# A change to a kernel

A Trainium2 kernel in raw Bass. Each change is traced through the code before it is run; then its result is given, and at the end why.

## The inputs

From the reference program:

~~~python
kernel_name = 'mk_rec_standalone_d1_rec_r8_f6c60e'
_drawn_inputs = setup_inputs
def setup_inputs(seed: int=0):
    np.random.seed(seed)
    _w = jnp.asarray
    def _rec_inputs():
        import jax
        import jax.numpy as jnp
        _rk = jax.random.key(seed)
        r_x = -0.000520686 + 1.00062 * jax.random.normal(jax.random.fold_in(_rk, 1), (512, 32, 32), jnp.float32)
        return r_x
    r_x = _rec_inputs()
    def _L0_rec_setup():
        import jax, jax.numpy as jnp
        import numpy as np
        def _cin(x, Ws, bs):
            B, F, D = x.shape
            h = x
            directs = []
            n_layers = len(Ws)
            for i, (W, b) in enumerate(zip(Ws, bs)):
                O = W.shape[0]
                H = h.shape[1]
                z = jnp.einsum('bhd,bmd,ohm->bod', h, x, W.reshape(O, H, F))
                z = jax.nn.relu(z + b[None, :, None])
                if i < n_layers - 1:
                    half = O // 2
                    h, direct = (z[:, :half, :], z[:, half:, :])
                else:
                    direct = z
                directs.append(direct)
            out = jnp.concatenate(directs, axis=1)
            return jnp.sum(out, axis=-1)
        key = jax.random.key(seed)
        ks = jax.random.split(key, 4)
        B, F, D = (256, 32, 32)
        x = jax.random.normal(ks[0], (B, F, D), dtype=jnp.float32)
        W0 = jax.random.normal(ks[1], (128, 32 * F), dtype=jnp.float32) * 0.05
        W1 = jax.random.normal(ks[2], (128, 64 * F), dtype=jnp.float32) * 0.05
        W2 = jax.random.normal(ks[3], (1, 64 * F), dtype=jnp.float32) * 0.05
        return {'x': x, 'W0': W0, 'b0': jnp.zeros((128,), jnp.float32), 'W1': W1, 'b1': jnp.zeros((128,), jnp.float32), 'W2': W2, 'b2': jnp.zeros((1,), jnp.float32)}
    _L0_rec_all = _L0_rec_setup()
    _L0_rec_in = {k: v for k, v in _L0_rec_all.items() if k in ('W0', 'b0', 'W1', 'b1', 'W2', 'b2')}
    del _L0_rec_all
    return {'r_x': r_x, 'L0_rec_W0': _L0_rec_in['W0'], 'L0_rec_b0': _L0_rec_in['b0'], 'L0_rec_W1': _L0_rec_in['W1'], 'L0_rec_b1': _L0_rec_in['b1'], 'L0_rec_W2': _L0_rec_in['W2'], 'L0_rec_b2': _L0_rec_in['b2']}
def setup_inputs(seed=0):
    import zlib
    import numpy as np
    out = dict(_drawn_inputs(seed))
    spreads = {'L0_rec_b0': (0.0, 0.1), 'L0_rec_b1': (0.0, 0.1)}
    factors = {}
    for name, (base, spread) in spreads.items():
        noise = np.random.default_rng([zlib.crc32(name.encode()), seed]).standard_normal(out[name].shape)
        drawn = base * np.exp(spread * noise) if base else spread * noise
        out[name] = jnp.asarray(drawn.astype(out[name].dtype))
    for name, factor in factors.items():
        out[name] = (out[name] * factor).astype(out[name].dtype)
    return out
~~~

## The kernel

This version passes the check below.

~~~python
from contextlib import ExitStack
import concourse.bass as bass
from concourse import mybir
F32 = mybir.dt.float32
F32R = mybir.dt.float32r
BF16 = mybir.dt.bfloat16
ALU = mybir.AluOpType
ACT = mybir.ActivationFunctionType
AX_X = mybir.AxisListType.X
P = 128
FIELDS = 32
D = 32
CHUNK = 512
PAIR = 2 * CHUNK
HALF = 64
T0 = 5
T1 = 16
SLOTS = T0 + T1
SYM_ROWS = 16 * FIELDS + FIELDS // 2
PARTS = 3
RING = 7
AHEAD = 4
GROUP = 4
LO_ON_VECTOR = (1, 4, 7, 9, 14, 16, 19)
LO_LAG = 2
B_PAIR = PAIR // D
LAYER2_TILE = 5
BLOCKS = PAIR // P
Q = PAIR // 4
STACKED = T0 - 1
PARTS_AT = {T0 + 5 * g + 2 * step: (step, g + 1) for g in range(3) for step in range(PARTS)}
CUTS = {T0 + 5 * g + 2 * step + 1: (step, g + 1) for g in range(3) for step in range(PARTS - 1)}
def count_lo(k, on_vector, first=0):
    return sum((s in LO_ON_VECTOR) == on_vector for s in range(first, k + 1))
class Slot:
    def __init__(self, i, k, last=False):
        first = T0 if last else 0
        self.k, self.i = k, i
        self.layer1 = k >= T0
        self.pair = i if self.layer1 else i + 1
        self.tile = k - T0 if self.layer1 else k
        self.before = T0 + SLOTS * i + (k - first)
        self.done = self.before + 1
        self.ring = (T0 + (SLOTS * i if last else 0) + k - first) % RING
        if self.layer1 and self.tile < 2:
            self.spread_free = None if isinstance(i, int) and i == 0 else self.before - 1 - (T0 - first)
        else:
            self.spread_free = self.before - 1
        self.on_vector = k in LO_ON_VECTOR
        self.stacked = k == STACKED
        self.lo = (count_lo(T0 - 1, self.on_vector) + count_lo(SLOTS - 1, self.on_vector) * i
                   + count_lo(k, self.on_vector, first))
class FirstSlot(Slot):
    def __init__(self, k):
        self.k, self.layer1, self.pair, self.tile = k, False, 0, k
        self.before, self.done = k, k + 1
        self.ring = k % RING
        self.on_vector = k in LO_ON_VECTOR
        self.stacked = k == STACKED
        self.lo = count_lo(k, self.on_vector)
def cin_kernel(nc, x, x_wrapped, x_cols, w0_straight, w0_mirrored, b0, w1, b1, w2, b2, sel, ident, pick_b, out):
    n_cols = x.shape[1]
    pairs = n_cols // PAIR
    last = pairs - 1
    q_cols = n_cols // 4
    group_cols = GROUP * Q
    samples = n_cols // D
    with ExitStack() as ctx:
        def sb(name, shape, dt=F32):
            return ctx.enter_context(nc.sbuf_tensor(name, shape, dt))
        def psum(name, shape):
            return ctx.enter_context(nc.psum_tensor(name, shape, F32))
        def sem(name):
            return ctx.enter_context(nc.semaphore(name))
        w0a = sb("w0a", [P, T0, P])
        w0b = sb("w0b", [P, T0, P])
        w1s = sb("w1s", [P, T1, P])
        w0_hi = sb("w0_hi", [P, T0, P], F32R)
        w0_lo = sb("w0_lo", [P, STACKED, P], F32R)
        w1_hi = sb("w1_hi", [P, T1, P], F32R)
        w1_lo = sb("w1_lo", [P, T1, P], F32R)
        w2s = sb("w2s", [HALF, FIELDS])
        b0s = sb("b0s", [P, 1])
        b1s = sb("b1s", [P, 1])
        b2s = sb("b2s", [P, 1])
        sels = sb("sels", [PARTS * FIELDS, T1, P], BF16)
        idents = sb("idents", [P, P])
        pick_bs = sb("pick_bs", [P, 4])
        xq = sb("xq", [P, 2, group_cols])
        xq_parts = sb("xq_parts", [P, PARTS, group_cols], BF16)
        xp = sb("xp", [PARTS * FIELDS, PAIR], BF16)
        x4 = sb("x4", [P, PAIR])
        x_shifted = sb("x_shifted", [P, T0, PAIR])
        xt = sb("xt", [P, n_cols // P * FIELDS])
        prod = sb("prod", [P, RING, PAIR])
        hi = sb("hi", [P, RING, PAIR], F32R)
        lo = sb("lo", [P, RING, PAIR], F32R)
        h1 = sb("h1", [P, PAIR])
        h2 = sb("h2", [HALF, PAIR])
        direct = sb("direct", [P, PAIR])
        sums = sb("sums", [P, samples + B_PAIR])
        v = sb("v", [P, BLOCKS * FIELDS])
        z2_in = sb("z2_in", [P, BLOCKS * pairs])
        z2 = sb("z2", [P, BLOCKS * pairs])
        res = sb("res", [P, 4, P + 1])
        xe = psum("xe", [P, 2, 2, CHUNK])
        acc0 = psum("acc0", [P, 2, CHUNK])
        acc1 = psum("acc1", [P, 2, CHUNK])
        parts_dram = nc.dram_tensor("parts_scratch", (P, PARTS, q_cols), BF16, kind="Internal").ap()
        x_shifted_zeroed = sem("x_shifted_zeroed")
        w0_loaded = sem("w0_loaded")
        w1_loaded = sem("w1_loaded")
        small_loaded = sem("small_loaded")
        final_loaded = sem("final_loaded")
        w0_summed = sem("w0_summed")
        w_hi_ready = sem("w_hi_ready")
        w_lo_ready = sem("w_lo_ready")
        xq_loaded = [sem(f"xq_loaded{place}") for place in range(2)]
        part_ready = sem("part_ready")
        rest_ready = sem("rest_ready")
        parts_stored = sem("parts_stored")
        xp_loaded = sem("xp_loaded")
        layer0_loaded = sem("layer0_loaded")
        xt_loaded = sem("xt_loaded")
        xe_ready = sem("xe_ready")
        prod_ready = sem("prod_ready")
        hi_ready = sem("hi_ready")
        lo_vector_ready = sem("lo_vector_ready")
        lo_pool_ready = sem("lo_pool_ready")
        slot_done = sem("slot_done")
        h1_ready = sem("h1_ready")
        direct0_ready = sem("direct0_ready")
        direct1_ready = sem("direct1_ready")
        h2_ready = sem("h2_ready")
        direct_summed = sem("direct_summed")
        u_ready = sem("u_ready")
        v_ready = sem("v_ready")
        z2_summed = sem("z2_summed")
        z2_ready = sem("z2_ready")
        turned = sem("turned")
        z2_final = sem("z2_final")
        res_ready = sem("res_ready")
        stored = sem("stored")
        block = ctx.enter_context(nc.Block())
        x_q = x.rearrange("m (q j i) -> j m q i", j=4, i=Q)
        parts_q = parts_dram.rearrange("(j m) r n -> r m j n", j=4)
        n_groups = pairs // GROUP
        layer0_dmas = 4 + 4 + 3
        @block.sync
        def _(sp):
            def load_xq(g):
                if g >= 2:
                    sp.wait_ge(part_ready, PARTS * (g - 1))
                for j in range(4):
                    sp.dma_start(xq[j * FIELDS:(j + 1) * FIELDS, g % 2, :].rearrange("p (q i) -> p q i", i=Q),
                                 x_q[j][:, g * GROUP:(g + 1) * GROUP, :]).then_inc(xq_loaded[g % 2], 16)
            def load_parts(q):
                for r in range(PARTS):
                    sp.dma_start(xp[r * FIELDS:(r + 1) * FIELDS, :].rearrange("p (j i) -> p j i", i=Q),
                                 parts_q[r][:, :, bass.ds(q * Q, Q)]).then_inc(xp_loaded, 16)
            def load_layer0(q):
                cols = bass.ds(q * PAIR, PAIR)
                for j in range(4):
                    rows = slice(j * FIELDS, (j + 1) * FIELDS)
                    sp.dma_start(x4[rows, :], x[:, cols]).then_inc(layer0_loaded, 16)
                    for_tiles = bass.AP(x_wrapped.tensor, j * n_cols, [[n_cols, FIELDS], [4 * n_cols, STACKED], [1, n_cols]])
                    sp.dma_start(x_shifted[rows, 0:STACKED, :], for_tiles[:, :, cols]).then_inc(layer0_loaded, 16)
                    if j < 3:
                        rest = slice(j * FIELDS, j * FIELDS + FIELDS // 2)
                        sp.dma_start(x_shifted[rest, STACKED, :], x[FIELDS // 2:, cols]).then_inc(layer0_loaded, 16)
            sp.wait_ge(x_shifted_zeroed, 1)
            load_layer0(0)
            sp.dma_start(w0a[:, :, :], w0_straight).then_inc(w0_loaded, 16)
            sp.dma_start(w0b[:, :, :], w0_mirrored).then_inc(w0_loaded, 16)
            load_xq(0)
            sp.dma_start(w1s[:, :, :], w1).then_inc(w1_loaded, 16)
            sp.dma_start(b0s[:, :], b0).then_inc(small_loaded, 16)
            sp.dma_start(b1s[:, :], b1).then_inc(small_loaded, 16)
            sp.dma_start(w2s[:, :], w2.rearrange("a (h m) -> (a h) m", m=FIELDS)).then_inc(small_loaded, 16)
            sp.dma_start(b2s[:, :], b2).then_inc(small_loaded, 16)
            sp.dma_start(sels[:, :, :], sel).then_inc(small_loaded, 16)
            sp.wait_ge(parts_stored, 16)
            load_parts(0)
            sp.wait_ge(prod_ready, T0)
            load_layer0(1)
            load_xq(1)
            load_xq(2)
            sp.dma_start(xt[:, :], x_cols).then_inc(xt_loaded, 16)
            sp.dma_start(idents[:, :], ident).then_inc(final_loaded, 16)
            sp.dma_start(pick_bs[:, :], pick_b).then_inc(final_loaded, 16)
            load_xq(3)
            def refill(q):
                sp.wait_ge(prod_ready, T0 + SLOTS * (q - 2) + T0)
                load_layer0(q)
                sp.wait_ge(xe_ready, T1 * (q - 1))
                load_parts(q - 1)
            refill(2)
            sp.wait_ge(parts_stored, 16 * n_groups)
            with sp.Fori(3, pairs) as q:
                refill(q)
            sp.wait_ge(xe_ready, T1 * last)
            load_parts(last)
            sp.wait_ge(res_ready, 9)
            sp.dma_start(out.rearrange("(q r) c -> q r c", r=4), res[:, :, :]).then_inc(stored, 16)
            sp.wait_ge(stored, 16)
        @block.tensor
        def _(pe):
            def spread(slot):
                if slot.tile == 0:
                    pe.wait_ge(xp_loaded, 16 * PARTS * (slot.pair + 1))
                if slot.spread_free is not None:
                    pe.wait_ge(prod_ready, slot.spread_free)
                for c in range(2):
                    mm = pe.matmul(xe[:, slot.tile % 2, c, :], sels[:, slot.tile, :], xp[:, c * CHUNK:(c + 1) * CHUNK],
                                   start=True, stop=True)
                mm.then_inc(xe_ready, 1)
            def contract(slot, c):
                acc = acc1 if slot.layer1 else acc0
                w_hi, w_lo, tiles = (w1_hi, w1_lo, T1) if slot.layer1 else (w0_hi, w0_lo, T0)
                cols = slice(c * CHUNK, (c + 1) * CHUNK)
                if c == 0:
                    pe.wait_ge(hi_ready, slot.done)
                    if slot.stacked:
                        pe.wait_ge(lo_vector_ready if slot.on_vector else lo_pool_ready, slot.lo)
                first, final = slot.tile == 0, slot.tile == tiles - 1
                if slot.stacked:
                    mm = pe.matmul(acc[:, c, :], w_hi[:, slot.tile, :], hi[:, slot.ring, cols], start=False, stop=True)
                    if c == 1:
                        mm.then_inc(slot_done, 1)
                    return
                pe.matmul(acc[:, c, :], w_hi[:, slot.tile, :], hi[:, slot.ring, cols], start=first, stop=False)
                pe.matmul(acc[:, c, :], w_lo[:, slot.tile, :], hi[:, slot.ring, cols], start=False, stop=False)
                if c == 0:
                    pe.wait_ge(lo_vector_ready if slot.on_vector else lo_pool_ready, slot.lo)
                mm = pe.matmul(acc[:, c, :], w_hi[:, slot.tile, :], lo[:, slot.ring, cols], start=False, stop=final)
                if c == 1:
                    mm.then_inc(slot_done, 1)
            def layer2(i, place, free):
                pe.wait_ge(prod_ready, free)
                pe.wait_ge(h2_ready, i + 1)
                for a in range(BLOCKS):
                    mm = pe.matmul(xe[:, place, 0, a * FIELDS:(a + 1) * FIELDS], h2[:, a * P:(a + 1) * P], w2s[:, :],
                                   start=True, stop=True)
                mm.then_inc(u_ready, 1)
            def body(i, is_first=False, is_last=False, before_last=False):
                first_k = T0 if is_last else 0
                slots = [Slot(i, k, is_last) for k in range(first_k, SLOTS)]
                after = [] if is_last else [Slot(i + 1, k, before_last) for k in range(T0 if before_last else 0, SLOTS)]
                ahead = slots[AHEAD:] + after[:AHEAD]
                for n, slot in enumerate(slots):
                    if slot.k == 0:
                        pe.wait_ge(h1_ready, 2 * (i + 1))
                        pe.wait_ge(direct0_ready, i + 1)
                    if slot.k == T0 and not is_first:
                        pe.wait_ge(direct1_ready, i)
                        pe.wait_ge(h2_ready, i)
                    if n < len(ahead) and ahead[n].layer1:
                        if slot.layer1 and slot.tile == LAYER2_TILE + 1 and not is_first:
                            pe.wait_ge(v_ready, i)
                        spread(ahead[n])
                    for c in range(2):
                        contract(slot, c)
                    if slot.layer1 and slot.tile == LAYER2_TILE and not is_first:
                        layer2(i - 1, (slot.tile + 1 + AHEAD) % 2, slot.done + AHEAD - 1)
            pe.wait_ge(w_hi_ready, 1)
            pe.wait_ge(w_lo_ready, 2)
            opening = [FirstSlot(k) for k in range(T0)]
            for slot in opening:
                for c in range(2):
                    contract(slot, c)
            pe.wait_ge(w_hi_ready, 2)
            pe.wait_ge(w_lo_ready, 3)
            pe.wait_ge(small_loaded, 16 * 5)
            body(0, is_first=True)
            with pe.Fori(1, last - 1) as i:
                body(i)
            body(last - 1, before_last=True)
            body(last, is_last=True)
            layer2(last, 0, T0 + SLOTS * last + T1)
            pe.wait_ge(final_loaded, 32)
            pe.wait_ge(direct_summed, pairs + 1)
            for r in range(4):
                if r >= 2:
                    pe.wait_ge(res_ready, 2 * (r - 1))
                for half in range(2):
                    rows = slice(half * HALF, (half + 1) * HALF)
                    start = half * B_PAIR + r
                    mm = pe.transpose((acc0, acc1)[half][:, r % 2, 0:HALF],
                                      sums[rows, start:start + samples - 3:4], idents[rows, rows])
                mm.then_inc(turned, 1)
            pe.wait_ge(z2_ready, 1)
            pe.matmul(xe[:, 1, 0, 0:4], z2[:, :], pick_bs[:, :], start=True, stop=True).then_inc(z2_final, 1)
        @block.vector
        def _(dve):
            dve.memset(x_shifted[:, STACKED, :], 0.0).then_inc(x_shifted_zeroed, 1)
            def cut(step, g):
                dve.wait_ge(part_ready, PARTS * g + step + 1)
                dve.tensor_tensor(xq[:, g % 2, :], xq[:, g % 2, :], xq_parts[:, step, :], ALU.subtract).then_inc(rest_ready, 1)
            dve.wait_ge(w0_loaded, 32)
            dve.tensor_tensor(w0a[:, :, :], w0a[:, :, :], w0b[:, :, :], ALU.add).then_inc(w0_summed, 1)
            dve.wait_ge(w_hi_ready, 1)
            dve.tensor_tensor(w0_lo[:, :, :], w0a[:, 0:STACKED, :], w0_hi[:, 0:STACKED, :].bitcast(F32), ALU.subtract).then_inc(w_lo_ready, 1)
            mid = slice(FIELDS, 2 * FIELDS)
            dve.tensor_tensor(w0_hi[mid, STACKED, :], w0a[mid, STACKED, :], w0_hi[mid, STACKED, :].bitcast(F32),
                              ALU.subtract).then_inc(w_lo_ready, 1)
            def multiply(slot):
                if not isinstance(slot.done, int) or slot.done > RING:
                    dve.wait_ge(slot_done, slot.done - RING)
                if slot.layer1:
                    dve.wait_ge(xe_ready, T1 * slot.pair + slot.tile + 1)
                    spread = xe[:, slot.tile % 2, :, :].rearrange("p c n -> p (c n)")
                    dve.tensor_tensor(prod[:, slot.ring, :], spread, h1[:, :], ALU.mult).then_inc(prod_ready, 1)
                else:
                    dve.tensor_tensor(prod[:, slot.ring, :], x_shifted[:, slot.tile, :], x4[:, :],
                                      ALU.mult).then_inc(prod_ready, 1)
            def make_lo(slot):
                dve.wait_ge(hi_ready, slot.done)
                rows = slice(2 * FIELDS, 3 * FIELDS) if slot.stacked else slice(0, P)
                to = hi if slot.stacked else lo
                dve.tensor_tensor(to[rows, slot.ring, :], prod[rows, slot.ring, :], hi[rows, slot.ring, :].bitcast(F32),
                                  ALU.subtract).then_inc(lo_vector_ready, 1)
            def slots_of(slots, after):
                for n, slot in enumerate(slots):
                    multiply(slot)
                    if n >= LO_LAG and slots[n - LO_LAG].on_vector:
                        make_lo(slots[n - LO_LAG])
                    after(slot)
                for slot in slots[-LO_LAG:]:
                    if slot.on_vector:
                        make_lo(slot)
            def sum_direct(i, rows):
                dve.tensor_reduce(sums[rows, bass.ds(i * B_PAIR, B_PAIR)],
                                  direct[rows, :].rearrange("p (b d) -> p b d", d=D), AX_X, ALU.add).then_inc(direct_summed, 1)
            def layer2(i, place):
                dve.wait_ge(u_ready, i + 1)
                dve.tensor_tensor(v[:, :], xe[:, place, 0, 0:BLOCKS * FIELDS],
                                  xt[:, bass.ds(i * (BLOCKS * FIELDS), BLOCKS * FIELDS)], ALU.mult).then_inc(v_ready, 1)
                dve.wait_ge(v_ready, i + 1)
                dve.tensor_reduce(z2_in[:, bass.ds(i * BLOCKS, BLOCKS)], v[:, :].rearrange("p (a m) -> p a m", m=FIELDS),
                                  AX_X, ALU.add).then_inc(z2_summed, 1)
            def body(i, is_first=False, is_last=False):
                def after(slot):
                    if slot.k == T0 - 1:
                        dve.wait_ge(h1_ready, 2 * (i + 1))
                    if is_first and slot.k in CUTS:
                        cut(*CUTS[slot.k])
                    if slot.layer1 and slot.tile == LAYER2_TILE + AHEAD:
                        dve.wait_ge(direct0_ready, i + 1)
                        if not is_first:
                            dve.wait_ge(direct1_ready, i)
                        sum_direct(i, slice(0, HALF) if is_first else slice(0, P))
                        if not is_first:
                            layer2(i - 1, (slot.tile + 1) % 2)
                if is_last:
                    dve.wait_ge(h1_ready, 2 * (i + 1))
                else:
                    dve.wait_ge(layer0_loaded, 16 * layer0_dmas * (i + 2))
                slots_of([Slot(i, k, is_last) for k in range(T0 if is_last else 0, SLOTS)], after)
            dve.wait_ge(layer0_loaded, 16 * layer0_dmas)
            slots_of([FirstSlot(k) for k in range(T0)], lambda slot: None)
            cut(0, 0)
            dve.wait_ge(w_hi_ready, 2)
            dve.tensor_tensor(w1_lo[:, :, :], w1s[:, :, :], w1_hi[:, :, :].bitcast(F32), ALU.subtract).then_inc(w_lo_ready, 1)
            cut(1, 0)
            body(0, is_first=True)
            dve.wait_ge(xt_loaded, 16)
            with dve.Fori(1, last) as i:
                body(i)
            body(last, is_last=True)
            dve.wait_ge(direct1_ready, pairs)
            sum_direct(pairs, slice(HALF, P))
            layer2(last, 0)
            for r in range(4):
                dve.wait_ge(turned, r + 1)
                for half, acc in enumerate((acc0, acc1)):
                    dve.tensor_copy(res[:, r, half * HALF:(half + 1) * HALF], acc[:, r % 2, 0:HALF]).then_inc(res_ready, 1)
            dve.wait_ge(z2_final, 1)
            dve.tensor_copy(res[:, :, P:P + 1], xe[:, 1, 0, 0:4].rearrange("p (r a) -> p r a", a=1)).then_inc(res_ready, 1)
        @block.gpsimd
        def _(pool):
            def slots_of(slots):
                for slot in slots:
                    if not slot.on_vector:
                        pool.wait_ge(hi_ready, slot.done)
                        pool.tensor_tensor(lo[:, slot.ring, :], prod[:, slot.ring, :], hi[:, slot.ring, :].bitcast(F32),
                                           ALU.subtract).then_inc(lo_pool_ready, 1)
            slots_of([FirstSlot(k) for k in range(T0)])
            with pool.Fori(0, last) as i:
                slots_of([Slot(i, k) for k in range(SLOTS)])
            slots_of([Slot(last, k, True) for k in range(T0, SLOTS)])
        @block.scalar
        def _(act):
            def part(step, g):
                if step:
                    act.wait_ge(rest_ready, step + 2 * g)
                else:
                    act.wait_ge(xq_loaded[g % 2], 64 * (g // 2 + 1))
                    if g:
                        act.wait_ge(parts_stored, 16 * g)
                act.activation(xq_parts[:, step, :], xq[:, g % 2, :], ACT.Copy).then_inc(part_ready, 1)
            def store_parts(g):
                act.wait_ge(part_ready, PARTS * (g + 1))
                act.dma_start(parts_dram[:, :, g * group_cols:(g + 1) * group_cols], xq_parts[:, :, :]).then_inc(parts_stored, 16)
            act.wait_ge(w0_summed, 1)
            act.activation(w0_hi[:, :, :], w0a[:, :, :], ACT.Copy).then_inc(w_hi_ready, 1)
            def make_hi(slot):
                act.wait_ge(prod_ready, slot.done)
                act.activation(hi[:, slot.ring, :], prod[:, slot.ring, :], ACT.Copy).then_inc(hi_ready, 1)
            def leave_layer0(i, done, is_first=False):
                act.wait_ge(slot_done, done)
                if not is_first:
                    act.wait_ge(prod_ready, T0 + SLOTS * i)
                for half in range(2):
                    act.activation(h1[half * HALF:(half + 1) * HALF, :],
                                   acc0[0:HALF, :, :].rearrange("p c n -> p (c n)"), ACT.Relu,
                                   bias=b0s[0:HALF, :]).then_inc(h1_ready, 1)
                if not is_first:
                    act.wait_ge(direct_summed, i)
                act.activation(direct[0:HALF, :], acc0[HALF:P, :, :].rearrange("p c n -> p (c n)"), ACT.Relu,
                               bias=b0s[HALF:P, :]).then_inc(direct0_ready, 1)
            def leave_layer1(i, done):
                act.wait_ge(slot_done, done)
                act.wait_ge(direct_summed, i + 1)
                act.activation(h2[:, :], acc1[0:HALF, :, :].rearrange("p c n -> p (c n)"), ACT.Relu,
                               bias=b1s[0:HALF, :]).then_inc(h2_ready, 1)
                act.activation(direct[HALF:P, :], acc1[HALF:P, :, :].rearrange("p c n -> p (c n)"), ACT.Relu,
                               bias=b1s[HALF:P, :]).then_inc(direct1_ready, 1)
            def body(i, is_first=False, is_last=False):
                leave_layer0(i, T0 if is_first else T0 + SLOTS * (i - 1) + T0, is_first)
                for slot in [Slot(i, k, is_last) for k in range(T0 if is_last else 0, SLOTS)]:
                    make_hi(slot)
                    if not is_first and slot.k == (T0 if is_last else T0 - 2):
                        leave_layer1(i - 1, T0 + SLOTS * i)
                    if is_first and slot.k - 1 in PARTS_AT and PARTS_AT[slot.k - 1][0] == PARTS - 1:
                        store_parts(PARTS_AT[slot.k - 1][1])
                    if is_first and slot.k in PARTS_AT:
                        part(*PARTS_AT[slot.k])
            for k in range(T0):
                make_hi(FirstSlot(k))
                if k == 1:
                    part(0, 0)
            act.wait_ge(w1_loaded, 16)
            act.activation(w1_hi[:, :, :], w1s[:, :, :], ACT.Copy).then_inc(w_hi_ready, 1)
            part(1, 0)
            part(2, 0)
            store_parts(0)
            act.wait_ge(small_loaded, 16 * 5)
            body(0, is_first=True)
            with act.Fori(1, last) as i:
                body(i)
            body(last, is_last=True)
            leave_layer1(last, T0 + SLOTS * last + T1)
            act.wait_ge(z2_summed, pairs)
            act.activation(z2[:, :], z2_in[:, :], ACT.Relu, bias=b2s[:, :]).then_inc(z2_ready, 1)
def kernel(r_x, L0_rec_W0, L0_rec_b0, L0_rec_W1, L0_rec_b1, L0_rec_W2, L0_rec_b2):
    import numpy as np
    import ml_dtypes
    import concourse.bacc as bacc
    from concourse.bass_utils import run_bass_kernel_spmd
    samples, fields, d = r_x.shape
    x = np.ascontiguousarray(np.asarray(r_x).transpose(1, 0, 2)).reshape(fields, samples * d)
    x_cols = np.ascontiguousarray(x.reshape(fields, -1, P).transpose(2, 1, 0)).reshape(P, -1)
    w0 = np.asarray(L0_rec_W0).reshape(P, fields, fields)
    straight = np.zeros((P, T0, P), w0.dtype)
    mirrored = np.zeros((P, T0, P), w0.dtype)
    for s in range(17):
        m = np.arange(fields if s < 16 else fields // 2)
        for copy in range(3 if s == 16 else 1):
            rows = (s % 4 + copy) * fields + m
            straight[rows, s // 4] = w0[:, m, (m + s) % fields].T
            if s:
                mirrored[rows, s // 4] = w0[:, (m + s) % fields, m].T
    w1 = np.asarray(L0_rec_W1).reshape(P, HALF, T1, 2).transpose(3, 1, 2, 0)
    w1 = np.ascontiguousarray(w1).reshape(P, T1, P)
    sel = np.zeros((PARTS, fields, T1, P), np.float32)
    for t in range(T1):
        for half in range(2):
            sel[:, 2 * t + half, t, half * HALF:(half + 1) * HALF] = 1
    sel = sel.reshape(PARTS * fields, T1, P).astype(ml_dtypes.bfloat16)
    ident = np.eye(P, dtype=np.float32)
    pick_b = np.repeat(np.eye(4, dtype=np.float32), d, axis=0)
    arrays = {
        "x": x, "x_wrapped": np.concatenate([x, x[:fields // 2]]), "x_cols": x_cols, "w0_straight": straight, "w0_mirrored": mirrored,
        "b0": np.asarray(L0_rec_b0).reshape(P, 1), "w1": w1, "b1": np.asarray(L0_rec_b1).reshape(P, 1),
        "w2": np.asarray(L0_rec_W2), "b2": np.ascontiguousarray(np.broadcast_to(np.asarray(L0_rec_b2).reshape(1, 1), (P, 1))),
        "sel": sel, "ident": ident, "pick_b": pick_b,
    }
    nc = bacc.Bacc("TRN2", target_bir_lowering=False, num_devices=1)
    ins = {n: nc.dram_tensor(f"in_{n}", v.shape, mybir.dt.from_np(v.dtype), kind="ExternalInput").ap()
           for n, v in arrays.items()}
    out = nc.dram_tensor("out_0", (samples, P + 1), F32, kind="ExternalOutput").ap()
    cin_kernel(nc, *ins.values(), out)
    r = run_bass_kernel_spmd(nc, [{f"in_{n}": v for n, v in arrays.items()}], core_ids=[0])
    return r.results[0]["out_0"]
~~~

## The check

Each version is built for the chip and then run in the instruction-level simulator with its race detector on. The run must end, and the outputs must be finite and agree with the reference within bounds. A version can fail by a data race, a semaphore race, a deadlock, NaN or inf, wrong values, a read of memory that it has not written, or a refusal by the build. The simulator fills memory that was never written with NaN and refuses most reads of bytes that still belong to an earlier tile.

## Change 1, to the kernel above

~~~diff
--- before.py
+++ after.py
@@ -20,7 +20,6 @@
 PARTS = 3
 RING = 7
 AHEAD = 4
-GROUP = 4
 LO_ON_VECTOR = (1, 4, 7, 9, 14, 16, 19)
 LO_LAG = 2
 B_PAIR = PAIR // D
@@ -28,8 +27,10 @@
 BLOCKS = PAIR // P
 Q = PAIR // 4
 STACKED = T0 - 1
-PARTS_AT = {T0 + 5 * g + 2 * step: (step, g + 1) for g in range(3) for step in range(PARTS)}
-CUTS = {T0 + 5 * g + 2 * step + 1: (step, g + 1) for g in range(3) for step in range(PARTS - 1)}
+ROUND_AT = {6: 0, 9: 1, 12: 2}
+REST_AT = {7: 0, 10: 1}
+DIRECT0_AT = 18
+H2_AT, DIRECT1_AT = 3, 4
 def count_lo(k, on_vector, first=0):
     return sum((s in LO_ON_VECTOR) == on_vector for s in range(first, k + 1))
 class Slot:
@@ -63,7 +64,6 @@
     pairs = n_cols // PAIR
     last = pairs - 1
     q_cols = n_cols // 4
-    group_cols = GROUP * Q
     samples = n_cols // D
     with ExitStack() as ctx:
         def sb(name, shape, dt=F32):
@@ -86,8 +86,9 @@
         sels = sb("sels", [PARTS * FIELDS, T1, P], BF16)
         idents = sb("idents", [P, P])
         pick_bs = sb("pick_bs", [P, 4])
-        xq = sb("xq", [P, 2, group_cols])
-        xq_parts = sb("xq_parts", [P, PARTS, group_cols], BF16)
+        xq = sb("xq", [P, Q])
+        xq_parts = sb("xq_parts", [P, PARTS, Q], BF16)
+        x_rest = sb("x_rest", [PARTS * FIELDS, PAIR])
         xp = sb("xp", [PARTS * FIELDS, PAIR], BF16)
         x4 = sb("x4", [P, PAIR])
         x_shifted = sb("x_shifted", [P, T0, PAIR])
@@ -107,15 +108,17 @@
         acc0 = psum("acc0", [P, 2, CHUNK])
         acc1 = psum("acc1", [P, 2, CHUNK])
         parts_dram = nc.dram_tensor("parts_scratch", (P, PARTS, q_cols), BF16, kind="Internal").ap()
-        x_shifted_zeroed = sem("x_shifted_zeroed")
         w0_loaded = sem("w0_loaded")
         w1_loaded = sem("w1_loaded")
         small_loaded = sem("small_loaded")
+        sel_loaded = sem("sel_loaded")
         final_loaded = sem("final_loaded")
         w0_summed = sem("w0_summed")
         w_hi_ready = sem("w_hi_ready")
         w_lo_ready = sem("w_lo_ready")
-        xq_loaded = [sem(f"xq_loaded{place}") for place in range(2)]
+        first_part_ready = sem("first_part_ready")
+        first_rest_ready = sem("first_rest_ready")
+        xq_loaded = sem("xq_loaded")
         part_ready = sem("part_ready")
         rest_ready = sem("rest_ready")
         parts_stored = sem("parts_stored")
@@ -144,70 +147,58 @@
         block = ctx.enter_context(nc.Block())
         x_q = x.rearrange("m (q j i) -> j m q i", j=4, i=Q)
         parts_q = parts_dram.rearrange("(j m) r n -> r m j n", j=4)
-        n_groups = pairs // GROUP
-        layer0_dmas = 4 + 4 + 3
+        layer0_dmas = 1 + 4 + 1
+        x4_source = bass.AP(x.tensor, 0, [[0, 4], [n_cols, FIELDS], [1, n_cols]])
+        last_source = bass.AP(x_wrapped.tensor, FIELDS // 2 * n_cols, [[0, 4], [n_cols, FIELDS], [1, n_cols]])
         @block.sync
         def _(sp):
-            def load_xq(g):
-                if g >= 2:
-                    sp.wait_ge(part_ready, PARTS * (g - 1))
-                for j in range(4):
-                    sp.dma_start(xq[j * FIELDS:(j + 1) * FIELDS, g % 2, :].rearrange("p (q i) -> p q i", i=Q),
-                                 x_q[j][:, g * GROUP:(g + 1) * GROUP, :]).then_inc(xq_loaded[g % 2], 16)
+            def load_xq(q):
+                sp.dma_start(xq[:, :], x_q[:, :, bass.ds(q, 1), :]).then_inc(xq_loaded, 16)
             def load_parts(q):
+                sp.wait_ge(parts_stored, 16 * q)
+                sp.wait_ge(xe_ready, T1 * q)
                 for r in range(PARTS):
                     sp.dma_start(xp[r * FIELDS:(r + 1) * FIELDS, :].rearrange("p (j i) -> p j i", i=Q),
                                  parts_q[r][:, :, bass.ds(q * Q, Q)]).then_inc(xp_loaded, 16)
             def load_layer0(q):
                 cols = bass.ds(q * PAIR, PAIR)
+                sp.dma_start(x4[:, :], x4_source[:, :, cols]).then_inc(layer0_loaded, 16)
                 for j in range(4):
                     rows = slice(j * FIELDS, (j + 1) * FIELDS)
-                    sp.dma_start(x4[rows, :], x[:, cols]).then_inc(layer0_loaded, 16)
                     for_tiles = bass.AP(x_wrapped.tensor, j * n_cols, [[n_cols, FIELDS], [4 * n_cols, STACKED], [1, n_cols]])
                     sp.dma_start(x_shifted[rows, 0:STACKED, :], for_tiles[:, :, cols]).then_inc(layer0_loaded, 16)
-                    if j < 3:
-                        rest = slice(j * FIELDS, j * FIELDS + FIELDS // 2)
-                        sp.dma_start(x_shifted[rest, STACKED, :], x[FIELDS // 2:, cols]).then_inc(layer0_loaded, 16)
-            sp.wait_ge(x_shifted_zeroed, 1)
+                sp.dma_start(x_shifted[:, STACKED, :], last_source[:, :, cols]).then_inc(layer0_loaded, 16)
+            def refill(q):
+                sp.wait_ge(prod_ready, T0 + SLOTS * (q - 2) + T0)
+                load_layer0(q)
+                sp.wait_ge(part_ready, PARTS * (q - 1))
+                load_xq(q)
+                load_parts(q - 1)
             load_layer0(0)
-            sp.dma_start(w0a[:, :, :], w0_straight).then_inc(w0_loaded, 16)
-            sp.dma_start(w0b[:, :, :], w0_mirrored).then_inc(w0_loaded, 16)
-            load_xq(0)
-            sp.dma_start(w1s[:, :, :], w1).then_inc(w1_loaded, 16)
-            sp.dma_start(b0s[:, :], b0).then_inc(small_loaded, 16)
+            load_xq(1)
             sp.dma_start(b1s[:, :], b1).then_inc(small_loaded, 16)
             sp.dma_start(w2s[:, :], w2.rearrange("a (h m) -> (a h) m", m=FIELDS)).then_inc(small_loaded, 16)
             sp.dma_start(b2s[:, :], b2).then_inc(small_loaded, 16)
-            sp.dma_start(sels[:, :, :], sel).then_inc(small_loaded, 16)
-            sp.wait_ge(parts_stored, 16)
-            load_parts(0)
             sp.wait_ge(prod_ready, T0)
+            sp.wait_ge(first_rest_ready, 1)
             load_layer0(1)
-            load_xq(1)
-            load_xq(2)
             sp.dma_start(xt[:, :], x_cols).then_inc(xt_loaded, 16)
             sp.dma_start(idents[:, :], ident).then_inc(final_loaded, 16)
             sp.dma_start(pick_bs[:, :], pick_b).then_inc(final_loaded, 16)
-            load_xq(3)
-            def refill(q):
-                sp.wait_ge(prod_ready, T0 + SLOTS * (q - 2) + T0)
-                load_layer0(q)
-                sp.wait_ge(xe_ready, T1 * (q - 1))
-                load_parts(q - 1)
-            refill(2)
-            sp.wait_ge(parts_stored, 16 * n_groups)
-            with sp.Fori(3, pairs) as q:
+            with sp.Fori(2, pairs) as q:
                 refill(q)
-            sp.wait_ge(xe_ready, T1 * last)
             load_parts(last)
-            sp.wait_ge(res_ready, 9)
+            sp.wait_ge(res_ready, 3)
             sp.dma_start(out.rearrange("(q r) c -> q r c", r=4), res[:, :, :]).then_inc(stored, 16)
             sp.wait_ge(stored, 16)
         @block.tensor
         def _(pe):
             def spread(slot):
                 if slot.tile == 0:
-                    pe.wait_ge(xp_loaded, 16 * PARTS * (slot.pair + 1))
+                    if isinstance(slot.pair, int) and slot.pair == 0:
+                        pe.wait_ge(first_part_ready, 4)
+                    else:
+                        pe.wait_ge(xp_loaded, 16 * PARTS * slot.pair)
                 if slot.spread_free is not None:
                     pe.wait_ge(prod_ready, slot.spread_free)
                 for c in range(2):
@@ -242,6 +233,14 @@
                     mm = pe.matmul(xe[:, place, 0, a * FIELDS:(a + 1) * FIELDS], h2[:, a * P:(a + 1) * P], w2s[:, :],
                                    start=True, stop=True)
                 mm.then_inc(u_ready, 1)
+            def turn(half, summed):
+                pe.wait_ge(direct_summed, summed)
+                rows = slice(half * HALF, (half + 1) * HALF)
+                for r in range(4):
+                    start = half * B_PAIR + r
+                    mm = pe.transpose((acc0, acc1)[half][:, 0, r * HALF:(r + 1) * HALF],
+                                      sums[rows, start:start + samples - 3:4], idents[rows, rows])
+                mm.then_inc(turned, 1)
             def body(i, is_first=False, is_last=False, before_last=False):
                 first_k = T0 if is_last else 0
                 slots = [Slot(i, k, is_last) for k in range(first_k, SLOTS)]
@@ -254,6 +253,8 @@
                     if slot.k == T0 and not is_first:
                         pe.wait_ge(direct1_ready, i)
                         pe.wait_ge(h2_ready, i)
+                    if is_last and slot.k == SLOTS - 1:
+                        turn(0, pairs)
                     if n < len(ahead) and ahead[n].layer1:
                         if slot.layer1 and slot.tile == LAYER2_TILE + 1 and not is_first:
                             pe.wait_ge(v_ready, i)
@@ -268,41 +269,24 @@
             for slot in opening:
                 for c in range(2):
                     contract(slot, c)
-            pe.wait_ge(w_hi_ready, 2)
-            pe.wait_ge(w_lo_ready, 3)
-            pe.wait_ge(small_loaded, 16 * 5)
+            pe.wait_ge(w_hi_ready, 3)
+            pe.wait_ge(w_lo_ready, 4)
+            pe.wait_ge(sel_loaded, 16)
             body(0, is_first=True)
             with pe.Fori(1, last - 1) as i:
                 body(i)
             body(last - 1, before_last=True)
+            pe.wait_ge(final_loaded, 32)
             body(last, is_last=True)
             layer2(last, 0, T0 + SLOTS * last + T1)
-            pe.wait_ge(final_loaded, 32)
-            pe.wait_ge(direct_summed, pairs + 1)
-            for r in range(4):
-                if r >= 2:
-                    pe.wait_ge(res_ready, 2 * (r - 1))
-                for half in range(2):
-                    rows = slice(half * HALF, (half + 1) * HALF)
-                    start = half * B_PAIR + r
-                    mm = pe.transpose((acc0, acc1)[half][:, r % 2, 0:HALF],
-                                      sums[rows, start:start + samples - 3:4], idents[rows, rows])
-                mm.then_inc(turned, 1)
+            turn(1, pairs + 1)
             pe.wait_ge(z2_ready, 1)
             pe.matmul(xe[:, 1, 0, 0:4], z2[:, :], pick_bs[:, :], start=True, stop=True).then_inc(z2_final, 1)
         @block.vector
         def _(dve):
-            dve.memset(x_shifted[:, STACKED, :], 0.0).then_inc(x_shifted_zeroed, 1)
-            def cut(step, g):
-                dve.wait_ge(part_ready, PARTS * g + step + 1)
-                dve.tensor_tensor(xq[:, g % 2, :], xq[:, g % 2, :], xq_parts[:, step, :], ALU.subtract).then_inc(rest_ready, 1)
-            dve.wait_ge(w0_loaded, 32)
-            dve.tensor_tensor(w0a[:, :, :], w0a[:, :, :], w0b[:, :, :], ALU.add).then_inc(w0_summed, 1)
-            dve.wait_ge(w_hi_ready, 1)
-            dve.tensor_tensor(w0_lo[:, :, :], w0a[:, 0:STACKED, :], w0_hi[:, 0:STACKED, :].bitcast(F32), ALU.subtract).then_inc(w_lo_ready, 1)
-            mid = slice(FIELDS, 2 * FIELDS)
-            dve.tensor_tensor(w0_hi[mid, STACKED, :], w0a[mid, STACKED, :], w0_hi[mid, STACKED, :].bitcast(F32),
-                              ALU.subtract).then_inc(w_lo_ready, 1)
+            def take_off(step, q):
+                dve.wait_ge(part_ready, PARTS * (q - 1) + step + 1)
+                dve.tensor_tensor(xq[:, :], xq[:, :], xq_parts[:, step, :], ALU.subtract).then_inc(rest_ready, 1)
             def multiply(slot):
                 if not isinstance(slot.done, int) or slot.done > RING:
                     dve.wait_ge(slot_done, slot.done - RING)
@@ -342,8 +326,8 @@
                 def after(slot):
                     if slot.k == T0 - 1:
                         dve.wait_ge(h1_ready, 2 * (i + 1))
-                    if is_first and slot.k in CUTS:
-                        cut(*CUTS[slot.k])
+                    if not is_last and slot.k in REST_AT:
+                        take_off(REST_AT[slot.k], i + 1)
                     if slot.layer1 and slot.tile == LAYER2_TILE + AHEAD:
                         dve.wait_ge(direct0_ready, i + 1)
                         if not is_first:
@@ -356,12 +340,25 @@
                 else:
                     dve.wait_ge(layer0_loaded, 16 * layer0_dmas * (i + 2))
                 slots_of([Slot(i, k, is_last) for k in range(T0 if is_last else 0, SLOTS)], after)
+            def after_first(slot):
+                if slot.k == 1:
+                    dve.wait_ge(w0_loaded, 32)
+                    dve.tensor_tensor(w0a[:, :, :], w0a[:, :, :], w0b[:, :, :], ALU.add).then_inc(w0_summed, 1)
+                if slot.k == 2:
+                    dve.wait_ge(first_part_ready, 1)
+                    dve.tensor_tensor(x_rest[:, :], x4[0:PARTS * FIELDS, :], xp[:, :], ALU.subtract).then_inc(first_rest_ready, 1)
+                if slot.k == 3:
+                    dve.wait_ge(w_hi_ready, 1)
+                    dve.tensor_tensor(w0_lo[:, :, :], w0a[:, 0:STACKED, :], w0_hi[:, 0:STACKED, :].bitcast(F32),
+                                      ALU.subtract).then_inc(w_lo_ready, 1)
+                    mid = slice(FIELDS, 2 * FIELDS)
+                    dve.tensor_tensor(w0_hi[mid, STACKED, :], w0a[mid, STACKED, :], w0_hi[mid, STACKED, :].bitcast(F32),
+                                      ALU.subtract).then_inc(w_lo_ready, 1)
             dve.wait_ge(layer0_loaded, 16 * layer0_dmas)
-            slots_of([FirstSlot(k) for k in range(T0)], lambda slot: None)
-            cut(0, 0)
-            dve.wait_ge(w_hi_ready, 2)
-            dve.tensor_tensor(w1_lo[:, :, :], w1s[:, :, :], w1_hi[:, :, :].bitcast(F32), ALU.subtract).then_inc(w_lo_ready, 1)
-            cut(1, 0)
+            slots_of([FirstSlot(k) for k in range(T0)], after_first)
+            third = slice(2 * FIELDS, 3 * FIELDS)
+            dve.wait_ge(first_part_ready, 2)
+            dve.tensor_tensor(x_rest[third, :], x_rest[third, :], xp[third, :], ALU.subtract).then_inc(first_rest_ready, 1)
             body(0, is_first=True)
             dve.wait_ge(xt_loaded, 16)
             with dve.Fori(1, last) as i:
@@ -370,10 +367,8 @@
             dve.wait_ge(direct1_ready, pairs)
             sum_direct(pairs, slice(HALF, P))
             layer2(last, 0)
-            for r in range(4):
-                dve.wait_ge(turned, r + 1)
-                for half, acc in enumerate((acc0, acc1)):
-                    dve.tensor_copy(res[:, r, half * HALF:(half + 1) * HALF], acc[:, r % 2, 0:HALF]).then_inc(res_ready, 1)
+            dve.wait_ge(turned, 2)
+            dve.tensor_copy(res[:, :, HALF:P], acc1[:, 0, 0:4 * HALF].rearrange("p (r a) -> p r a", a=HALF)).then_inc(res_ready, 1)
             dve.wait_ge(z2_final, 1)
             dve.tensor_copy(res[:, :, P:P + 1], xe[:, 1, 0, 0:4].rearrange("p (r a) -> p r a", a=1)).then_inc(res_ready, 1)
         @block.gpsimd
@@ -385,71 +380,104 @@
                         pool.tensor_tensor(lo[:, slot.ring, :], prod[:, slot.ring, :], hi[:, slot.ring, :].bitcast(F32),
                                            ALU.subtract).then_inc(lo_pool_ready, 1)
             slots_of([FirstSlot(k) for k in range(T0)])
+            for half in range(2):
+                tiles = slice(half * T1 // 2, (half + 1) * T1 // 2)
+                pool.wait_ge(w_hi_ready, 2 + half)
+                pool.tensor_tensor(w1_lo[:, tiles, :], w1s[:, tiles, :], w1_hi[:, tiles, :].bitcast(F32),
+                                   ALU.subtract).then_inc(w_lo_ready, 1)
             with pool.Fori(0, last) as i:
                 slots_of([Slot(i, k) for k in range(SLOTS)])
             slots_of([Slot(last, k, True) for k in range(T0, SLOTS)])
         @block.scalar
         def _(act):
-            def part(step, g):
+            act.dma_start(w0a[:, :, :], w0_straight).then_inc(w0_loaded, 16)
+            act.dma_start(w0b[:, :, :], w0_mirrored).then_inc(w0_loaded, 16)
+            act.dma_start(sels[:, :, :], sel).then_inc(sel_loaded, 16)
+            act.dma_start(w1s[:, :, :], w1).then_inc(w1_loaded, 16)
+            act.dma_start(b0s[:, :], b0).then_inc(small_loaded, 16)
+            def part(step, q):
                 if step:
-                    act.wait_ge(rest_ready, step + 2 * g)
+                    act.wait_ge(rest_ready, 2 * (q - 1) + step)
                 else:
-                    act.wait_ge(xq_loaded[g % 2], 64 * (g // 2 + 1))
-                    if g:
-                        act.wait_ge(parts_stored, 16 * g)
-                act.activation(xq_parts[:, step, :], xq[:, g % 2, :], ACT.Copy).then_inc(part_ready, 1)
-            def store_parts(g):
-                act.wait_ge(part_ready, PARTS * (g + 1))
-                act.dma_start(parts_dram[:, :, g * group_cols:(g + 1) * group_cols], xq_parts[:, :, :]).then_inc(parts_stored, 16)
-            act.wait_ge(w0_summed, 1)
-            act.activation(w0_hi[:, :, :], w0a[:, :, :], ACT.Copy).then_inc(w_hi_ready, 1)
+                    act.wait_ge(xq_loaded, 16 * q)
+                    if not isinstance(q, int) or q > 1:
+                        act.wait_ge(parts_stored, 16 * (q - 1))
+                act.activation(xq_parts[:, step, :], xq[:, :], ACT.Copy).then_inc(part_ready, 1)
+            def store_parts(q):
+                act.wait_ge(part_ready, PARTS * q)
+                act.dma_start(parts_dram[:, :, bass.ds(q * Q, Q)], xq_parts[:, :, :]).then_inc(parts_stored, 16)
             def make_hi(slot):
                 act.wait_ge(prod_ready, slot.done)
                 act.activation(hi[:, slot.ring, :], prod[:, slot.ring, :], ACT.Copy).then_inc(hi_ready, 1)
-            def leave_layer0(i, done, is_first=False):
+            def leave_hidden0(i, half, is_first=False):
+                if half == 0 and not is_first:
+                    act.wait_ge(prod_ready, T0 + SLOTS * i)
+                act.activation(h1[half * HALF:(half + 1) * HALF, :], acc0[0:HALF, :, :].rearrange("p c n -> p (c n)"),
+                               ACT.Relu, bias=b0s[0:HALF, :]).then_inc(h1_ready, 1)
+            def leave_direct0(i, done):
                 act.wait_ge(slot_done, done)
-                if not is_first:
-                    act.wait_ge(prod_ready, T0 + SLOTS * i)
-                for half in range(2):
-                    act.activation(h1[half * HALF:(half + 1) * HALF, :],
-                                   acc0[0:HALF, :, :].rearrange("p c n -> p (c n)"), ACT.Relu,
-                                   bias=b0s[0:HALF, :]).then_inc(h1_ready, 1)
-                if not is_first:
+                if not isinstance(i, int) or i > 0:
                     act.wait_ge(direct_summed, i)
                 act.activation(direct[0:HALF, :], acc0[HALF:P, :, :].rearrange("p c n -> p (c n)"), ACT.Relu,
                                bias=b0s[HALF:P, :]).then_inc(direct0_ready, 1)
-            def leave_layer1(i, done):
+            def leave_hidden1(i, done):
                 act.wait_ge(slot_done, done)
-                act.wait_ge(direct_summed, i + 1)
                 act.activation(h2[:, :], acc1[0:HALF, :, :].rearrange("p c n -> p (c n)"), ACT.Relu,
                                bias=b1s[0:HALF, :]).then_inc(h2_ready, 1)
+            def leave_direct1(i):
+                act.wait_ge(direct_summed, i + 1)
                 act.activation(direct[HALF:P, :], acc1[HALF:P, :, :].rearrange("p c n -> p (c n)"), ACT.Relu,
                                bias=b1s[HALF:P, :]).then_inc(direct1_ready, 1)
             def body(i, is_first=False, is_last=False):
-                leave_layer0(i, T0 if is_first else T0 + SLOTS * (i - 1) + T0, is_first)
-                for slot in [Slot(i, k, is_last) for k in range(T0 if is_last else 0, SLOTS)]:
+                first_k = T0 if is_last else 0
+                if is_first or is_last:
+                    leave_hidden0(i, 0, is_first)
+                    leave_hidden0(i, 1, is_first)
+                for slot in [Slot(i, k, is_last) for k in range(first_k, SLOTS)]:
                     make_hi(slot)
-                    if not is_first and slot.k == (T0 if is_last else T0 - 2):
-                        leave_layer1(i - 1, T0 + SLOTS * i)
-                    if is_first and slot.k - 1 in PARTS_AT and PARTS_AT[slot.k - 1][0] == PARTS - 1:
-                        store_parts(PARTS_AT[slot.k - 1][1])
-                    if is_first and slot.k in PARTS_AT:
-                        part(*PARTS_AT[slot.k])
-            for k in range(T0):
-                make_hi(FirstSlot(k))
-                if k == 1:
-                    part(0, 0)
+                    if not (is_first or is_last) and slot.k < 2:
+                        leave_hidden0(i, slot.k)
+                    if not is_first and slot.k == first_k + H2_AT:
+                        leave_hidden1(i - 1, T0 + SLOTS * i)
+                    if not is_first and slot.k == first_k + DIRECT1_AT:
+                        leave_direct1(i - 1)
+                    if not is_last:
+                        if slot.k in ROUND_AT:
+                            part(ROUND_AT[slot.k], i + 1)
+                            if ROUND_AT[slot.k] == PARTS - 1:
+                                store_parts(i + 1)
+                        if slot.k == DIRECT0_AT:
+                            leave_direct0(i + 1, T0 + SLOTS * i + T0)
+            second, third = slice(FIELDS, 2 * FIELDS), slice(2 * FIELDS, PARTS * FIELDS)
+            act.wait_ge(layer0_loaded, 16 * layer0_dmas)
+            act.activation(xp[:, :], x4[0:PARTS * FIELDS, :], ACT.Copy).then_inc(first_part_ready, 1)
+            make_hi(FirstSlot(0))
+            act.wait_ge(w0_summed, 1)
+            act.activation(w0_hi[:, :, :], w0a[:, :, :], ACT.Copy).then_inc(w_hi_ready, 1)
+            make_hi(FirstSlot(1))
+            make_hi(FirstSlot(2))
+            act.wait_ge(first_rest_ready, 1)
+            act.activation(xp[third, :], x_rest[third, :], ACT.Copy).then_inc(first_part_ready, 1)
+            make_hi(FirstSlot(3))
+            act.activation(xp[second, :], x_rest[second, :], ACT.Copy).then_inc(first_part_ready, 1)
+            make_hi(FirstSlot(4))
+            act.wait_ge(first_rest_ready, 2)
+            act.activation(xp[third, :], x_rest[third, :], ACT.Copy).then_inc(first_part_ready, 1)
             act.wait_ge(w1_loaded, 16)
-            act.activation(w1_hi[:, :, :], w1s[:, :, :], ACT.Copy).then_inc(w_hi_ready, 1)
-            part(1, 0)
-            part(2, 0)
-            store_parts(0)
-            act.wait_ge(small_loaded, 16 * 5)
+            for half in range(2):
+                tiles = slice(half * T1 // 2, (half + 1) * T1 // 2)
+                act.activation(w1_hi[:, tiles, :], w1s[:, tiles, :], ACT.Copy).then_inc(w_hi_ready, 1)
+            act.wait_ge(small_loaded, 16 * 4)
+            leave_direct0(0, T0)
             body(0, is_first=True)
             with act.Fori(1, last) as i:
                 body(i)
             body(last, is_last=True)
-            leave_layer1(last, T0 + SLOTS * last + T1)
+            act.wait_ge(turned, 1)
+            act.activation(res[:, :, 0:HALF], acc0[:, 0, 0:4 * HALF].rearrange("p (r a) -> p r a", a=HALF),
+                           ACT.Copy).then_inc(res_ready, 1)
+            leave_hidden1(last, T0 + SLOTS * last + T1)
+            leave_direct1(last)
             act.wait_ge(z2_summed, pairs)
             act.activation(z2[:, :], z2_in[:, :], ACT.Relu, bias=b2s[:, :]).then_inc(z2_ready, 1)
 def kernel(r_x, L0_rec_W0, L0_rec_b0, L0_rec_W1, L0_rec_b1, L0_rec_W2, L0_rec_b2):
~~~

### Trace

1. The diff in order.
- Constants: `GROUP`, `PARTS_AT`, `CUTS` go; `ROUND_AT`, `REST_AT`, `DIRECT0_AT`, `H2_AT`, `DIRECT1_AT` come.
- Buffers: `xq` is [P, Q], `xq_parts` [P, 3, Q], new `x_rest` [96, PAIR].
- Semaphores: `sel_loaded`, `first_part_ready`, `first_rest_ready` are new; `xq_loaded` becomes one; `x_shifted_zeroed` goes.
- sync: one DMA for `x4`, one for tile 4 of `x_shifted`, `load_xq` per pair, `load_parts` with its waits inside.
- tensor: pair 0 spread waits on `first_part_ready` 4; `turn` in two halves.
- vector: `take_off`, `after_first`, `x_rest` work; pool makes `w1_lo`.
- scalar: weight DMAs, `xp` for pair 0, split leave functions, the first `res` copy.

2. Numbers: n_cols = 512*32 = 16384, PAIR 1024, pairs 16, last 15, Q 256, samples 512. Space: `xq` falls from 8 KiB to 1 KiB per partition, `xq_parts` from 6 KiB to 1.5 KiB, `x_rest` adds 4 KiB. The sum shrinks.

3. Tile 4 of `x_shifted`. Before, each 32-row block of rows 0..95 held x[16:32] in its first 16 rows and zeros elsewhere. Now `last_source` gives x_wrapped rows 16..47 to each block. `x_wrapped` has 48 rows, so row 47 is in bounds. Weight rows for m>=16 and for block 3 are zero in `straight` and `mirrored`, so these finite products contribute 0. Block 1 of `w0_hi` becomes w - hi, zero where w is zero. Block 2 of `hi` is the low part. Values hold.

4. DMA shapes. `x4[:, :]` is [128, 1024] against [4, 32, 1024]; `xq[:, :]` is [128,256] against [4,32,1,256]. Is a shape mismatch refused? The old code already wrote `xp[...].rearrange("p (j i)...")` to match shapes. The element counts agree (131072 and 32768), and order is (j, m, column), the partition order. No printed rule says whether a DMA demands equal shapes; the Trainium skill does not say. The author's `x4_source` is clearly meant to be flattened this way; no line settles it.

5. First pair on scalar. It waits `layer0_loaded` 96 (6 DMAs, 16 each; all six needed). `xp[:, :]` = bf16(x4[0:96]), three copies in rows 0, 32, 64. Vector at k==2 waits `first_part_ready` 1 and writes `x_rest = x4 - xp`, f_rest=1. Scalar waits 1, writes `xp[third]` = bf16(rest), 2; `xp[second]`, 3. Vector waits `first_part_ready` 2 and reads xp[third]; `x_rest[third]` in place while scalar may be copying `x_rest[second]`: disjoint rows. Its read of `x_rest[third]` beside scalar's earlier read is ordered by the count 2. Same-engine read after write on `x_rest`: vector's own write at k==2 reached count 1, scalar waited for it before producing 2, so the order goes through. Scalar then waits f_rest 2 and rewrites `xp[third]`, 4. Vector's read of xp[third] is done by then. Parts are hi, mid, low: correct.

6. Operand quadrants: the `x_rest` subtraction has both inputs at partition 0; the third one at 64 for both. Ninety-six partitions from 0, and 32 from 32 or 64. Legal.

7. Opening deadlock? Vector k=0, 1, then waits `w0_loaded` 32 and sums. Scalar: xp, hi0, waits `w0_summed`, `w0_hi`, hi1, hi2 (prod 3). Vector k=2 multiplies before its `first_part_ready` wait, so prod reaches 3. After k=2, LO_LAG: `make_lo(slot 0)` is not on vector. Vector's n=3: multiply, make_lo(slot 1) needs hi 2: given. k==3 waits `w_hi_ready` 1: given. n=4: make_lo slot 2 is not vector; afterwards slots[-2:] 3, 4: slot 4 is on vector, needs hi 5. Scalar reaches hi 4 after f_rest 1 and hi 5 after prod 5. Then vector waits `first_part_ready` 2, given. No cycle.
`w_lo_ready`: vector's two increments need only `w_hi_ready` 1; pool's two need `w_hi_ready` 2 and 3. Tensor waits `w_lo_ready` 2 before the opening.

8. Can a different increment meet `w_lo_ready` >= 2? Pool waits `w_hi_ready` 2, which scalar raises only after hi5 and f_rest 2. Vector's f_rest 2 follows its k==3 instructions in program order, and after `make_lo(slot 4)`. Engine order of vector: its queue is strict FIFO, and the accounting of completion increments in order on one engine is what the kernel uses throughout. So pool's increments come after vector's two, through f_rest 2. Pool also first does FirstSlots 0, 2, 3, needing hi 4. The same chain guards it.

9. `x4` reuse: sync waits prod 5 and f_rest 1 before `load_layer0(1)`. Readers: products 0..4, the xp activation (before f_rest 1) and the `x_rest` subtraction. Covered. `w0a` reads are unaffected.

10. `small_loaded`: DMAs b1, w2, b2 on sync and b0 on scalar, 64 total; scalar waits 64. Tensor's `w2s` read comes after h2, which scalar wrote after that wait. `sels` has `sel_loaded`. `w1s` on pool follows `w_hi_ready`, which follows `w1_loaded`.

11. xq cycle. `load_xq(1)` gives 16. Body 0: k=6 part(0,1) waits `xq_loaded` 16; part_ready 1. Vector k=7 take_off(0,1) waits 1, rest 1. Scalar k=9 part(1,1) waits rest 1; part 2. Vector k=10 waits 2; rest 2. k=12 part(2,1) waits 2; part 3; store_parts(1) stores to columns 256..511, `parts_stored` 16. Middle: q=8: `part` waits `xq_loaded` 128 and stored 112. Refill(q) waits part_ready 3(q-1) before `load_xq(q)`; part 3(q-1) is the last reader of the previous xq, and vector's take_off writes precede it via rest. One DMA in flight on `xq_loaded` at a time: load q follows part of q-1, which waited for load q-1. No mixing.
`parts_stored` likewise waits 16(q-1) before part(0,q).

12. Scalar-vector ordering in the slots: at k=6 scalar does make_hi(6), part. Vector at k=7 after multiply(7) waits part: scalar needs only prod of slot 6. At k=9 scalar needs prod 9 and rest; vector at 7 goes on. Vector's multiply needs `slot_done` of done-7, well behind. No cycle. The `xq_loaded` wait for q: refill(q) needs prod 5+21(q-2)+5, i.e. body q-2 slot 4, and part_ready 3(q-1), from body q-2 k=12; part(0,q) is in body q-1. Fine.

13. `load_parts(q-1)` within refill(q): waits `parts_stored` 16(q-1) and `xe_ready` 16(q-1). For q=2, parts 1 wait store 16 (body 0 k=12) and xe 16: all of pair 0's spreads. Tensor needs xp_loaded 48*slot.pair for tile 0 of pair 1: 48. Good. Spread of pair 1 tile 0 runs AHEAD 4 in body 1: slot k=1 of body 1. Refill(3) waits prod of body 1 slot 4, layer0 for pair 3 needed in body 2: consistent. The last: load_parts(15) waits stored 240 (store_parts(15) in body 14) and xe 240; tensor waits 720 = 15*48. Good. Prior xp readers finished: `xe_ready` follows the second matmul, and tensor matmuls complete in program order.

14. Layer-0 leave. In body(i) k=18 scalar leave_direct0(i+1, T0+21i+5). Which slots produce acc0 for pair i+1? Body i slots 0..4, done count 5+21i+5. Scalar waits that, `direct_summed` i+1, writes direct[0:64]. Vector sums direct at tile 9 = k 14 in body i, producing direct_summed i+1; that sum waits direct0_ready i+1 (body i-1) and direct1_ready i (body i k=4). Good. Then in body i+1, slots 0 and 1 call leave_hidden0. Is h1 free? half 0 waits prod T0+21(i+1): all of body i's layer-1 products. Good. Does acc0 survive? Tensor at k==0 waits `h1_ready` 2(i+2) in body i+1 and `direct0_ready` i+2. Good: in body i, h1_ready 2(i+1), direct0 i+1.

15. Does tensor's k==0 block scalar? Scalar body i makes hi(0), then hidden half 0, hi(1), half 1. hi(0) needs prod slot 0, needing slot_done done-7, from body i-1. Vector at k=4 waits h1_ready. make_hi(1) needs prod slot 1 only. Half 0 waits prod of previous body. Slots 0..4 in ring need slot_done up to done-7, all earlier slots. Vector's make_lo(1) at n=3 needs hi slot 1. No cycle. Missing wait in hidden0 for slot_done? It follows leave_direct0's wait on scalar.

16. The last body: body 14 has leave_direct0(15, 5+294+5=304). Body 15: leave_hidden0 both halves at start, waits prod 320: body 14's end, made by vector before waiting h1. Vector's trailing make_lo in body 14 (slot 19) needs hi of slot 19, made. Scalar body 15: first_k 5; hidden1 at k=8, direct1 at k=9. hidden1(14) waits slot_done 320. Tensor in the last body waits at k==T0 direct1_ready 15 and h2_ready 15 before contracting slot 5. Scalar must make_hi slots 5..8 first: prods 5..8 need slot_done done-7: done for k=8 is 324, needs 317. k=9 needs 318, fine. direct1 waits direct_summed 15, from body 14. Vector make_lo(7) at n=4 needs hi(7). Fine.
Middle: H2_AT 3, DIRECT1_AT 4: hi(3), hidden1(i-1, 5+21i). Tensor slots 0..4 go on; at k=5 it waits. Products through slot 4 need nothing more; good. direct1(i-1) waits direct_summed i, from body i-1. Good.

17. h2 reuse: hidden1(i) rewrites h2 read by layer2(i-1) in body i at tile 5; slot_done 5+21(i+1) comes after those on tensor, FIFO. Good. Dropping the direct_summed wait is harmless there. acc1 is read by both before tensor's k==T0.

18. Turn: at the last body's slot k=20 tensor waits direct_summed 16, from vector's sum at k=14 of body 15 (needs direct0_ready 16, direct1_ready 15). It yields sums[0:64] for pairs 0..15 and direct1 rows for 0..14. Vector at k=14 needs slot_done far behind, then layer2(14) needs u_ready 15, issued at tile 5. Good. Transposes write acc0[:, 0, 0:256], [128,64] from [64,128]; columns start r, step 4, length 128. acc0's readers ended: hidden0(15), direct0(15). Is that ordered to tensor? Slot 5's product needed h1_ready 32 through vector, and direct_summed 16 followed direct0_ready 16. Good. No matmul writes acc0 in body 15.

19. Scalar waits `turned` 1 and reads acc0; turn(1) writes acc1: other bank. All hi's are already made. turn(1) waits direct_summed 17, which vector makes after direct1_ready 16. leave_hidden1(15) waits 341 = 5+315+21-5=336? T0+21*15+16 = 336, the total of opening 5, bodies 0..14 of 21, and 16: 5+315+16 = 336. Good. acc1 reads precede direct_summed 17; h2 read done? hidden1 precedes direct1 on scalar. acc1 columns 0:256 in one bank; vector's copy waits turned 2.

20. `res_ready` 3: scalar 1, vector 2. sync waits all three. Disjoint `res` columns. A wait at the total can be met only by all three.

21. layer2(15) on tensor comes before turn(1) and z2. xe[:,1] read by the last slot's multiply: layer2 waits prod 336. Good. z2 into xe place 1 after that.

22. `prod_ready` and `first_part_ready` ordering for xp: tensor waits 4. `parts_dram` q=0 is never read: load_parts starts at 1. Good. Scalar's DMA source `xq_parts` waits part_ready; the overwrite waits stored.

23. Weighing. No data or semaphore fault is found. The riskiest access is scalar's rewrite of `xp[third]`, closed by `act.wait_ge(first_rest_ready, 2)`; the one open question is the builder's view of the 2-D against 3-D or 4-D DMA shapes in step 4. The forecast is a pass.

Verdict before the run: it passes the check (chance of passing: 77 in 100).

### Result

The version deadlocked.

~~~text
DeadlockException: Deadlock detected!
simulate(): machine quiescent with 27 timeline(s) still parked — deadlock:
  core 0 I-144: parked on SemWait { wait: SyncWait { sync_type: semaphore, id: 134, ant_name: Some("res_ready"), wait_mode: sem_ge_imm, wait_value: Some(3), wait_reg: None }, receive_overhead_ns: 0 }
  core 0 I-1501: parked on SemWait { wait: SyncWait { sync_type: semaphore, id: 117, ant_name: Some("xe_ready"), wait_mode: sem_ge_imm, wait_value: Some(245), wait_reg: None }, receive_overhead_ns: 7 }
  core 0 I-1646: parked on SemWait { wait: SyncWait { sync_type: semaphore, id: 119, ant_name: Some("hi_ready"), wait_mode: sem_ge_imm, wait_value: Some(326), wait_reg: None }, receive_overhead_ns: 35 }
[cut]
~~~

## Trying a fix

Vector's I-1501 waits `xe_ready` 245 = 16*15 + 5, tile 4 (slot 9) of the last body. Pool's I-1646 waits `hi_ready` 326, slot 10; sync's I-144 waits `res_ready` 3. The rest is cut. Body 14 spreads slots 5 to 8. Tensor spreads slot 9 only at k = 5, after `pe.wait_ge(direct1_ready, i)` with i = 15. With `first_k` = 5, `slot.k == first_k + DIRECT1_AT` runs `leave_direct1(14)` after `make_hi` of slot 9, whose product needs that spread: a ring, set off by this line of the change. Step 16 checked only `slot_done`. The repair tried here leaves both halves of `acc1` by slot 8. Moving tensor's wait would endanger `acc1`, so scalar's last body uses slots 5 and 6. Middle bodies leave at layer-0 slots 3 and 4, needing no such spread.

~~~diff
--- before.py
+++ after.py
@@ -438,7 +438,7 @@
                     if not (is_first or is_last) and slot.k < 2:
                         leave_hidden0(i, slot.k)
-                    if not is_first and slot.k == first_k + H2_AT:
+                    if not is_first and slot.k == (T0 if is_last else H2_AT):
                         leave_hidden1(i - 1, T0 + SLOTS * i)
-                    if not is_first and slot.k == first_k + DIRECT1_AT:
+                    if not is_first and slot.k == (T0 + 1 if is_last else DIRECT1_AT):
                         leave_direct1(i - 1)
                     if not is_last:
~~~

Products 5 and 6 of the last body use spreads issued in body 14 and need at most `slot_done` 315. The leaves then wait for `slot_done` 320 and `direct_summed` 15, both raised by work of body 14, so `direct1_ready` reaches 15 and slot 9 is spread. No count, buffer or middle body changes. The remaining risk is a fault in the tail that the deadlock hid; its turns and `res_ready` total of 3 recount cleanly. Chance of passing: 88 in 100.

The patched version passed the check.

The passing run confirms the ring and its cure: the last body's leaves now come before slot 9. The patched version was not run on a chip. It gives up only the later leaves in the last body. "Moving tensor's wait would endanger `acc1`" is false of one place: between `spread(ahead[n])` and `contract(slot, c)` the wait would still guard `acc1` and would break the ring.

## Why change 1 failed

A wait may not stand, in its own engine's order, before work that the increments it counts need, directly or through other engines. The rule comes from the code's waits: tensor's `direct1_ready` wait precedes `spread(ahead[n])` in the same loop trip. The original kernel was protected by `slot.k == (T0 if is_last else T0 - 2)`. The same cycle would hang a chip (not run); the Trainium skill's "Debugging Trainium Hangs" page lists unsatisfiable semaphore waits as a cause.

The trace in hindsight. Step 16 went wrong. It noted tensor's wait "before contracting slot 5", then closed the slot that matters with "k=9 needs 318, fine." That tested only the ring wait on `slot_done`; the `xe_ready` wait that follows it in `multiply` was not counted, nor that `spread(ahead[n])` stands after tensor's wait.

The same step's middle-body check holds.

In the failing version, step 18's "Good" for `direct_summed` 16 and `u_ready` 15 describes events that are never reached; the patched version reaches them and passes. Step 4's doubt about DMA shapes is settled for this check by that pass. Step 19's "341=" is a slip that its own count of 336 corrects.

To carry over. When a change moves a consumer's release later by slot number, count for every body, the shortened last one included, how many slots the producer ran ahead, and test every wait of the slot that now precedes the release, not only its ring wait.
